# A change to a kernel

A Trainium2 kernel in raw Bass. Each change is traced through the code before it is run; then its result is given, and at the end why.

## The inputs

From the reference program:

~~~python
kernel_name = 'mk_perceiver_d1_seqx_r4_5a2f39'
~~~

The reference program's inputs, by name, type and shape:

~~~text
x: float32 [2, 256, 512]
ctx_2048: float32 [2, 4096, 512]
itok_BxS_0_1023: int32 [2, 256]
L0_xattn_W_kvc: float32 [512, 128]
L0_xattn_W_dq: float32 [512, 192]
L0_xattn_W_uq: float32 [192, 2048]
L0_xattn_W_qr: float32 [192, 1024]
L0_xattn_W_uk: float32 [128, 2048]
L0_xattn_W_kr: float32 [128, 64]
L0_xattn_W_uv: float32 [128, 2048]
L0_xattn_W_o: float32 [2048, 512]
L0_attn_Wq: float32 [512, 1024]
L0_attn_Wk: float32 [512, 512]
L0_attn_Wv: float32 [512, 512]
L0_attn_Wo: float32 [1024, 512]
L0_ffn_w_gate: float32 [1408, 512]
L0_ffn_w_up: float32 [1408, 512]
L0_ffn_w_down: float32 [512, 1408]
L0_ffn_up_reorder_index: int32 [512]
L0_ffn_down_reorder_index: int32 [1408]
~~~

## The kernel

This version passes the check below. Parts that the changes do not touch are left out, as marked.

~~~python
from contextlib import ExitStack, contextmanager
import numpy as np
import concourse.bass as bass
from concourse import mybir
F32 = mybir.dt.float32
BF16 = mybir.dt.bfloat16
I32 = mybir.dt.int32
U32 = mybir.dt.uint32
ALU = mybir.AluOpType
ACT = mybir.ActivationFunctionType
AX = mybir.AxisListType
P = 128
B, S, D = 2, 256, 512
LK = 4096
NT = B * S // P
TPB = S // P
DC = D // P
H, HD, KVC, QC, R = 16, 128, 128, 192, 64
QLO, QHI = P, QC - P
LOOKBACK = 8
WIN = LOOKBACK + 1
GQ = P // H
NG = P // GQ
GK = WIN * GQ
GN = 96
XSCALE = 1.0 / float(np.sqrt(np.float32(HD + R)))
NEG = -1e30
NH, NKV, AD = 16, 8, 64
REP = NH // NKV
SOFTCAP = 50.0
ASCALE = 256.0 ** -0.5
VW = 96
FI = 1408
FT = FI // NT
FCH = [(0, 128), (128, 128), (256, 96)]
NFC = NT * len(FCH)
FP8_MAX = 448.0
EPS = 1e-5
class Line:
    def __init__(self, name, sem, step):
        self.name, self.sem, self.step, self.n, self.base = name, sem, step, 0, 0
class Mark:
    def __init__(self, line, n, path):
        self.line, self.n, self.path = line, n, path
class Counter:
    def __init__(self, nc, es, plan):
        self.nc, self.es, self.plan = nc, es, plan
        self.new = {"K": {}, "opened": {}}
        self.lines, self.gates, self.stack, self.iters = {}, [], [], {}
        self.seen = {}
        self.eng = {"PE": nc.tensor, "ACT": nc.scalar, "DVE": nc.vector, "POOL": nc.gpsimd, "SP": nc.sync}
        self.spare = es.enter_context(nc.semaphore("s_spare"))
        for e in ("PE", "ACT", "DVE", "POOL"):
            self.line(e, 1)
    def line(self, name, step, software=False):
        assert not self.stack, "a line has to be made outside of the loops"
        ln = Line(name, self.es.enter_context(self.nc.semaphore("s_" + name)), step)
        self.lines[name] = ln
        off = 0 if software else max([k.get(name, 0) for k in self.plan["K"].values()] + [0])
        if off:
            self.nc.sync.sem_inc(ln.sem, off)
        ln.base = off
        return ln
    @property
    def path(self):
        return tuple(x[0] for x in self.stack)
    def done(self, line, ins, *gates):
        ln = self.lines[line]
        ins.then_inc(ln.sem, ln.step)
        ln.n += ln.step
        m = Mark(ln, ln.n, self.path)
        for g in gates:
            g.opened[-1][line] = m
        return m
    def wait(self, engs, *gates):
        for e in engs.split():
            for g in gates:
                for d in range(len(g.opened) - 1, -1, -1):
                    for m in g.opened[d].values():
                        self.wait_mark(e, m)
                    if g.opened[d]:
                        break
                    if d > 0:
                        for m in self.plan["opened"].get(self.stack[d - 1][0], {}).get(g.name, {}).values():
                            self.wait_mark(e, m, prev=True)
    def wait_mark(self, eng, mark, prev=False):
        key = (eng, mark.line.name, mark.path, prev)
        if self.seen.get(key, -1) >= mark.n:
            return
        self.seen[key] = mark.n
        ln = self.lines[mark.line.name]
        v = mark.n + ln.base
        active = {x[0]: x[1] for x in self.stack}
        expr = None
        for lp in mark.path:
            k = self.plan["K"].get(lp, {}).get(mark.line.name, 0)
            if lp in active:
                if k:
                    expr = active[lp] * k if expr is None else expr + active[lp] * k
            else:
                v += (self.iters[lp] - 1) * k
        if prev:
            v -= self.plan["K"].get(mark.path[-1], {}).get(mark.line.name, 0)
        self.eng[eng].wait_ge(ln.sem, v if expr is None else expr + v)
        if eng == "SP":
            self.hold(eng)
    def hold(self, *engs):
        for e in engs:
            self.eng[e].sem_inc(self.spare, 1)
    @contextmanager
    def loop(self, name, n):
# ... lines 112 to 114 left out
        with self.nc.Fori(0, n) as i:
            self.iters[name] = n
            self.stack.append((name, i))
            self.seen = {}
            for g in self.gates:
                g.opened.append({})
            yield i
            self.new["opened"][name] = {}
            for g in self.gates:
                inner = g.opened.pop()
                if inner:
# ... lines 126 to 135 left out
class Gate:
    def __init__(self, c, name):
        self.name = name
        self.opened = [{} for _ in range(len(c.stack) + 1)]
        c.gates.append(self)
class Buf:
    def __init__(self, c, name, t):
        self.c, self.name, self.t = c, name, t
        self.full, self.free = Gate(c, name + " full"), Gate(c, name + " free")
    def __getitem__(self, k):
        return self.t[k]
class Ring:
    def __init__(self, bufs):
        self.bufs, self.i, self.depth = bufs, 0, None
    def take(self):
        c = self.bufs[0].c
        if self.depth != c.path:
            self.depth, self.i = c.path, 0
        b = self.bufs[self.i % len(self.bufs)]
        self.i += 1
        return b
def build(nc, a, out, plan):
    with ExitStack() as es:
        c = Counter(nc, es, plan)
        T, A, V, G, SP = nc.tensor, nc.scalar, nc.vector, nc.gpsimd, nc.sync
        def sb(name, shape, dt=F32, scope=None):
            return Buf(c, name, (scope or es).enter_context(nc.sbuf_tensor(name, shape, dt)))
        banks = Ring([Buf(c, f"ps{i}", es.enter_context(nc.psum_tensor(f"ps{i}", [P, 512], F32))) for i in range(7)])
        psO = Buf(c, "psO", es.enter_context(nc.psum_tensor("psO", [P, 512], F32)))
        def dma_line(buf, software=False):
            ln = "d_" + buf.name
            if ln not in c.lines:
                c.line(ln, 16, software)
            return ln
        def load(buf, dst, src, eng="SP"):
            ln = dma_line(buf)
            h = c.eng[eng]
            with nc.allow_non_contiguous_dma(reason="strided weight or index layouts"):
                return c.done(ln, h.dma_start(dst, src), buf.full)
        wait, done = c.wait, c.done
        turn = [0]
        def evac(dst, dst_ap, bank, bank_ap, eng=None):
            if eng is None:
                eng = ("ACT", "DVE")[turn[0] % 2]
                turn[0] += 1
            wait(eng, bank.full)
            if eng == "ACT":
                ins = A.activation(dst_ap, bank_ap, ACT.Copy)
            else:
                ins = V.tensor_copy(dst_ap, bank_ap)
            return done(eng, ins, dst.full, bank.free)
        ident = sb("ident", [P, P])
        x1 = sb("x1", [P, NT * D])
        tab = sb("tab", [P, NT * P])
        half = sb("half", [P, 1])
        hN = sb("hN", [P, D])
        hT = sb("hT", [P, D])
        st = sb("st", [P, 12])
# ... lines 194 to 196 left out
        done("POOL", G.memset(half[:], -0.5), half.full)
        def layer_norm(xin, st=st, hN=hN):
            wait("DVE", x1.full)
            wait("POOL", half.full)
            wait("DVE", st.free)
            done("DVE", V.bn_stats(st[:, 0:6], xin), st.full)
            wait("DVE", st.full)
            c.hold("DVE")
            done("DVE", V.bn_aggr(st[:, 6:8], st[:, 0:6]), st.full)
            wait("DVE", st.full)
            done("DVE", V.tensor_scalar(st[:, 8:9], st[:, 7:8], EPS, None, ALU.add), st.full)
            wait("POOL", st.full)
            done("POOL", G.tensor_tensor(st[:, 9:10], st[:, 8:9], half[:], ALU.pow), st.full)
            wait("DVE", hN.free)
            wait("DVE", st.full)
            done("DVE", V.tensor_scalar(hN[:], xin, st[:, 6:7], st[:, 9:10], ALU.subtract, ALU.mult), hN.full, st.free, x1.free)
        def transpose_h():
            ps = banks.take()
            wait("PE", ps.free)
            wait("PE", hN.full)
            wait("PE", ident.full)
            for k in range(DC):
                ins = T.transpose(ps[:, k * P:(k + 1) * P], hN[:, k * P:(k + 1) * P], ident[:])
            done("PE", ins, ps.full, hN.free)
            wait("ACT", hT.free)
            evac(hT, hT[:], ps, ps[:], "ACT")
        def matmuls(parts, *gates):
            for o, terms in parts:
                for n, (l, rh) in enumerate(terms):
                    ins = T.matmul(o, l, rh, start=n == 0, stop=n == len(terms) - 1)
            return done("PE", ins, *gates)
        def rope(ps, heads, cs, sn, ra, rb, dst, dst_ap):
            hf = AD // 2
# ... lines 230 to 235 left out
            wait("DVE", rb.free)
            done("DVE", V.tensor_tensor(av, xv, cs.unsqueeze(1).to_broadcast([P, heads, AD]), ALU.mult), ra.full)
            for d0, s0 in ((0, hf), (hf, 0)):
                m = done("DVE", V.tensor_tensor(bv[:, :, d0:d0 + hf], xv[:, :, s0:s0 + hf],
                                              sn[:, d0:d0 + hf].unsqueeze(1).to_broadcast([P, heads, hf]), ALU.mult), rb.full, ps.free)
            wait("POOL", ra.full)
            wait("POOL", rb.full)
# ... lines 243 to 245 left out
        with ExitStack() as xs:
            xsb = lambda n, s, d=F32: sb(n, s, d, xs)
            g_lo = xsb("g_lo", [P, H * KVC])
            g_hi = xsb("g_hi", [P, H * KVC])
# ... lines 250 to 256 left out
            rt = xsb("rt", [P, WIN * 2 * R])
            segi = xsb("segi", [P, NT], I32)
            seg = xsb("seg", [P, NT + 1])
            beg = xsb("beg", [P, NT + 1])
            upos = xsb("upos", [P, NT])
            idxc = xsb("idxc", [P, 1], I32)
            idxr = xsb("idxr", [P, 1], I32)
            bstart = xsb("bstart", [P, NT + 1])
            pat = xsb("pat", [P, 2 * GK])
# ... lines 266 to 274 left out
            done("DVE", V.tensor_copy(seg[:, 0:NT], segi[:]), seg.full)
            wait("DVE", seg.full)
            done("DVE", V.tensor_copy(seg[:, NT:NT + 1], seg[:, 0:1]), seg.full)
            wait("DVE", seg.full)
            done("DVE", V.tensor_scalar(beg[:], seg[:], -float(LOOKBACK), 0.0, ALU.add, ALU.max), beg.full)
            wait("DVE", beg.full)
            done("DVE", V.tensor_scalar(beg[:], beg[:], float(LK - WIN), None, ALU.min), beg.full)
            wait("DVE", beg.full)
            done("DVE", V.tensor_tensor(upos[:], seg[:, 0:NT], beg[:, 0:NT], ALU.subtract), upos.full)
            def gather(t):
# ... lines 285 to 287 left out
                done("DVE", V.tensor_tensor(idxc[:], beg[:, bass.ds(t, 1)], bstart[:, bass.ds(t, 1)], ALU.add), idxc.full)
                done("DVE", V.tensor_copy(idxr[:], beg[:, bass.ds(t, 1)]), idxr.full)
                for buf, idx, src in ((cg, idxc, a["ctx"].rearrange("b s d -> (b s) d")), (rt, idxr, a["ktab"])):
                    ln = dma_line(buf, software=True)
                    wait("POOL", buf.free)
                    wait("POOL", idx.full)
                    c.hold("POOL")
                    done(ln, G.indirect_dma_start(buf[:], None, src, bass.IndirectOffsetOnAxis(ap=idx[:, 0:1], axis=0)),
                         buf.full, idx.free)
            gather(0)
# ... lines 298 to 309 left out
            done("DVE", V.tensor_copy(eg[:].rearrange("p (q h) -> p q h", h=H),
                                    ident[:].unsqueeze(2).to_broadcast([P, P, H])), eg.full)
            with ExitStack() as hs:
                HU = 4
# ... lines 314 to 321 left out
                with c.loop("heads", H // HU) as hi:
                    for s in range(HU):
                        w = sets[s]
                        col = hi * (HU * HD) + s * HD
                        for k, src in (("uq_lo", a["W_uq"][0:QLO, bass.ds(col, HD)]),
                                       ("uq_hi", a["W_uq"][QLO:QC, bass.ds(col, HD)]),
                                       ("uk", a["W_uk"][:, bass.ds(col, HD)]),
                                       ("uv", a["W_uv"][:, bass.ds(col, HD)]),
                                       ("wo", a["W_o"][bass.ds(col, HD), :])):
                            wait("SP", w[k].free)
                            load(w[k], w[k][:], src)
                        ps = banks.take()
                        wait("PE", ps.free)
# ... lines 335 to 379 left out
            def by_hq(buf, h0, n):
                return buf[:].rearrange("p (q h) -> p h q", h=H)[:, h0:h0 + n, :]
            with c.loop("tiles", NT) as ti:
                xin = x1[:, bass.ds(ti * D, D)]
# ... lines 384 to 387 left out
                uc = upos[:, bass.ds(ti, 1)]
                done("DVE", V.tensor_scalar(mtmp[:, 0:GK], pat[:, GK:], uc, NEG, ALU.is_gt, ALU.mult), mtmp.full)
                done("DVE", V.tensor_scalar(mtmp[:, GK:], pat[:, GK:], uc, -float(LOOKBACK), ALU.subtract, ALU.is_lt), mtmp.full)
                wait("DVE", mtmp.full)
                m1 = done("DVE", V.scalar_tensor_tensor(mtmp[:, GK:], mtmp[:, GK:], NEG, mtmp[:, 0:GK], ALU.mult, ALU.add), mtmp.full)
                wait("DVE", mtmp.full)
                done("DVE", V.tensor_tensor(msk[:, 0:GK], mtmp[:, GK:], pat[:, 0:GK], ALU.add), msk.full, mtmp.free)
                wait("PE", cg.full)
                wait("ACT DVE", kc.free)
                for s in range(WIN // 3):
# ... lines 398 to 412 left out
                    matmuls([(ps[:, 0:3 * P], [(wkvc[:, k * KVC:(k + 1) * KVC], cb[:, k * 3 * P:(k + 1) * 3 * P])
                                                   for k in range(DC)])], ps.full, cb.free)
                    src = ps[:, 0:3 * P].rearrange("p (j g q) -> p j g q", j=3, g=NG)
                    dst = kc[:, 0:NG * GK].rearrange("p (g j q) -> p j g q", g=NG, j=WIN)[:, 3 * s:3 * s + 3]
                    evac(kc, dst, ps, src, "DVE")
                wait("PE", rt.full)
                wait("ACT DVE", rtT.free)
# ... lines 420 to 462 left out
                for s in range(WIN // 3):
# ... lines 464 to 467 left out
                    done("DVE", V.tensor_tensor(kr[:, s * 3 * P:(s + 1) * 3 * P], ps[:, 0:3 * P],
                                              rtT[:, s * 3 * P:(s + 1) * 3 * P], ALU.mult), kr.full, ps.free, rtT.free)
                wait("ACT DVE", qr.free)
                wait("PE", qn.full)
# ... lines 472 to 483 left out
                def scores(n):
# ... lines 485 to 491 left out
                    p, s = pr.take(), sm.take()
                    sv = ps[:, 0:4 * GN].rearrange("p (g k) -> p g k", g=4)[:, :, 0:GK]
                    pv = p[:].rearrange("p (g k) -> p g k", g=4)
                    wait("DVE", ps.full)
                    wait("DVE", s.free)
                    wait("DVE", p.free)
                    done("DVE", V.tensor_reduce(s[:, 0:4], sv, AX.X, ALU.max), s.full)
                    wait("DVE", s.full)
                    done("DVE", V.tensor_tensor(pv, sv, s[:, 0:4].unsqueeze(2).to_broadcast([P, 4, GK]), ALU.subtract), p.full, ps.free)
                    wait("ACT", p.full)
                    done("ACT", A.activation(p[:], p[:], ACT.Exp, scale=XSCALE), p.full)
                    wait("DVE", p.full)
                    done("DVE", V.tensor_reduce(s[:, 4:8], pv, AX.X, ALU.add), s.full)
# ... lines 505 to 507 left out
                    wait("POOL", p.full)
                    done("POOL", G.tensor_tensor(pv, pv, s[:, 8:12].unsqueeze(2).to_broadcast([P, 4, GK]), ALU.mult), p.full, s.free)
                    return p
                def values(n, p):
                    ps = banks.take()
# ... lines 513 to 522 left out
                    wait("PE", q.full)
                    matmuls([(ps[:, i * P:(i + 1) * P], [(kn[:, (4 * n + i) * P:(4 * n + i + 1) * P],
                                                              q[:, i * P:(i + 1) * P])]) for i in range(4)], ps.full, q.free, kn.free)
                    evac(oc, oc[:, n * 512:(n + 1) * 512], ps, ps[:])
                def key_rows(n):
                    ps = banks.take()
                    wait("PE", ps.free)
                    for i in range(4):
                        g = 4 * n + i
                        ins = T.transpose(ps[0:GK, i * P:(i + 1) * P], kc[:, g * GK:(g + 1) * GK], ident[:])
                    done("PE", ins, ps.full, kc.free)
                    evac(kn, kn[0:GK, n * 512:(n + 1) * 512], ps, ps[0:GK, :])
                wait("ACT DVE", oc.free)
                wait("ACT DVE", kn.free)
                p0 = scores(0)
                key_rows(0)
                p1 = scores(1)
                key_rows(1)
                key_rows(2)
                wait("PE", kn.full)
                values(0, p0)
                p2 = scores(2)
                key_rows(3)
                wait("PE", kn.full)
                values(1, p1)
                p3 = scores(3)
                values(2, p2)
                values(3, p3)
                wait("PE", psO.free)
                wait("PE", oc.full)
                wait("PE", vo.full)
                ov = oc[:].rearrange("p (q h) -> p h q", h=H)
                matmuls([(psO[:], [(ov[:, h, :], vo[:, h * D:(h + 1) * D]) for h in range(H)])], psO.full, oc.free)
                wait("DVE", psO.full)
                done("DVE", V.tensor_tensor(xin, psO[:], xin, ALU.add), x1.full, psO.free)
        for e in ("PE", "ACT", "DVE", "POOL", "SP"):
            for o in ("PE", "ACT", "DVE", "POOL", "d_cg", "d_rt"):
                c.wait_mark(e, Mark(c.lines[o], c.lines[o].n, ()))
        qwg = sb("qwg", [P, DC * FI], BF16)
        qwu = sb("qwu", [P, DC * FI], BF16)
        qwd = sb("qwd", [P, NFC * D], BF16)
        wsg = sb("wsg", [P, FI])
        wsu = sb("wsu", [P, FI])
        wsd = sb("wsd", [P, D])
        identb = sb("identb", [P, P], BF16)
        ones = sb("ones", [P, P])
        done("DVE", V.tensor_copy(identb[:], ident[:]), identb.full)
        done("POOL", G.memset(ones[:], 1.0), ones.full)
        zeroed = done("POOL", G.memset(qwd[:], 0.0), qwd.full)
        def quant_scale(src, src_ap, segs, y, y_ap, s, *gates):
            rows = src_ap.shape[0]
            sv = src_ap.rearrange("p (s n) -> p s n", s=segs)
            yv = y_ap.rearrange("p (s n) -> p s n", s=segs)
            top, mul, inv, sc = (s[0:rows, i * 2:i * 2 + segs] for i in range(4))
            wait("DVE", src.full, s.free)
            done("DVE", V.tensor_reduce(top, sv, AX.X, ALU.max, apply_absolute_value=True), s.full)
            wait("DVE", s.full)
            done("DVE", V.reciprocal(inv, top), s.full)
            wait("DVE", s.full)
            done("DVE", V.tensor_scalar(mul, inv, FP8_MAX, None, ALU.mult), s.full)
            scaled = done("DVE", V.tensor_scalar(sc, top, 1.0 / FP8_MAX, None, ALU.mult), s.full)
            wait("ACT", src.full, s.full, y.free)
            for i in range(segs):
                done("ACT", A.activation(yv[:, i], sv[:, i], ACT.Copy, scale=mul[:, i:i + 1]), y.full, src.free, s.free, *gates)
            return sc
        def quant_magic(y, y_ap, m, m_ap):
            wait("DVE", y.full, m.free)
            done("DVE", V.tensor_scalar(m_ap.bitcast(U32), y_ap.bitcast(U32), 0x7F800000, 0x00400000,
                                        ALU.bitwise_and, ALU.bitwise_or), m.full)
            wait("DVE", m.full)
            done("DVE", V.tensor_scalar(m_ap, m_ap, 1.5 * 2.0 ** -6, 2.0 ** 20, ALU.max, ALU.mult), m.full)
            wait("POOL", m.full, y.full)
            done("POOL", G.tensor_tensor(y_ap, y_ap, m_ap, ALU.add), y.full)
        def quant_out(y, y_ap, m, m_ap, dst, dst_ap):
            wait("DVE", y.full, m.full, dst.free)
            done("DVE", V.tensor_tensor(dst_ap, y_ap, m_ap, ALU.subtract), dst.full, y.free, m.free)
        def diagonal(s, scale_ap, rows, dg):
            wait("DVE", dg.free, s.full, ident.full)
            done("DVE", V.tensor_scalar(dg[0:rows, 0:rows], ident[0:rows, 0:rows], scale_ap, None, ALU.mult), dg.full, s.free)
        def spread(dg, rows, dst, dst_ap):
            ps = banks.take()
            wait("PE", ps.free, dg.full, ones.full)
            matmuls([(ps[:, 0:rows], [(ones[0:rows, :], dg[0:rows, 0:rows])])], ps.full, dg.free)
            evac(dst, dst_ap, ps, ps[:, 0:rows], "ACT")
        with ExitStack() as ss:
            ssb = lambda n, s, d=F32: sb(n, s, d, ss)
            wk, wv = ssb("wk", [P, DC * NKV * AD]), ssb("wv", [P, DC * NKV * AD])
            wao = ssb("wao", [P, 8 * D])
            sn = ssb("sn", [P, NH * 2 * AD])
            kn2 = ssb("kn2", [P, NKV * P])
            sa, sbb = ssb("sa", [P, 512]), ssb("sbb", [P, 512])
            qT = ssb("qT", [P, NH * S])
            kT = ssb("kT", [P, NKV * S])
            v1 = ssb("v1", [P, TPB * NKV * VW])
            px = Ring([ssb(f"px{i}", [P, 3 * REP * P]) for i in range(2)])
            tri = ssb("tri", [P, P])
            rden = Ring([ssb(f"rden{i}", [P, 2 * REP]) for i in range(2)])
            yn = ssb("yn", [P, TPB * NH * AD])
            yT = ssb("yT", [P, NH * AD])
            wr = [ssb(f"wr{i}", [P, FI]) for i in range(4)]
            wm = ssb("wm", [P, FI])
            wsc = [ssb(f"wsc{i}", [P, 8]) for i in range(3)]
            di = [ssb(f"di{i}", [P, 1], I32) for i in range(3)]
            wb = ssb("wb", [P, FI], BF16)
            dgs = [ssb(f"dg{i}", [P, P]) for i in range(2)]
            for buf in di:
                dma_line(buf)
            for buf in wr:
                if buf is wr[len(FCH)]:
                    c.line("d_" + buf.name, 16)
                else:
                    c.line("g_" + buf.name, 16, software=True)
            load(wk, wk[:].rearrange("p (k n) -> p k n", k=DC), a["Wk"].rearrange("(k p) n -> p k n", p=P))
            load(wv, wv[:].rearrange("p (k n) -> p k n", k=DC), a["Wv"].rearrange("(k p) n -> p k n", p=P))
            load(wao, wao[:].rearrange("p (k n) -> p k n", k=8), a["Wo"].rearrange("(k p) n -> p k n", p=P))
            load(tri, tri[:], a["tri"])
            v1v = v1[:].rearrange("p (x w) -> p x w", w=VW)
            done("DVE", V.memset(v1v[:, :, AD:AD + 1], 1.0), v1.full)
            vz = done("DVE", V.memset(v1v[:, :, AD + 1:], 0.0), v1.full)
            for e in ("PE", "ACT", "DVE"):
                c.wait_mark(e, vz)
                c.wait_mark(e, zeroed)
            NPC = TPB * (len(FCH) + 1)
            def piece(b, p):
                ti, s = b * TPB + p // (len(FCH) + 1), p % (len(FCH) + 1)
                o, n = FCH[s] if s < len(FCH) else (None, P)
                return ti, o, n, wr[p % 4], wm, wsc[p % 3]
            def fetch_index(b, p):
                ti, o, n, _, _, _ = piece(b, p)
                if o is not None:
                    d = di[p % 3]
                    wait("SP", d.free)
                    load(d, d[0:n, :], a["d_idx"].rearrange("(n o) -> n o", o=1)[bass.ds(ti * FT + o, n), :])
            def fetch(b, p):
                ti, o, n, w, _, _ = piece(b, p)
                if o is None:
                    wait("SP", w.free)
                    done("d_" + w.name, SP.dma_start(w[:], a["w_down"][bass.ds(ti * P, P), :]), w.full)
                    return
                d = di[p % 3]
                wait("POOL", w.free, d.full)
                for i, src in enumerate((a["w_gate"], a["w_up"])):
                    c.hold("POOL")
                    done("g_" + w.name, G.indirect_dma_start(w[0:n, i * D:(i + 1) * D], None, src,
                                                             bass.IndirectOffsetOnAxis(ap=d[0:n, 0:1], axis=0)), w.full)
            def piece_scale(b, p):
                _, o, n, w, _, s = piece(b, p)
                ap = w[:] if o is None else w[0:n, 0:2 * D]
                quant_scale(w, ap, 1 if o is None else 2, w, ap, s, *([] if o is None else [di[p % 3].free]))
            def piece_magic(b, p):
                _, o, n, w, m, _ = piece(b, p)
                e = FI if o is None else 2 * D
                quant_magic(w, w[0:n, 0:e], m, m[0:n, 0:e])
            def piece_out(b, p):
                _, o, n, w, m, s = piece(b, p)
                e = FI if o is None else 2 * D
                quant_out(w, w[0:n, 0:e], m, m[0:n, 0:e], wb, wb[0:n, 0:e])
                for i in range(1 if o is None else 2):
                    diagonal(s, s[0:n, 6 + i:7 + i], n, dgs[i])
            def piece_transpose(b, p):
                ti, o, n, _, _, s = piece(b, p)
                if o is None:
                    spread(dgs[0], P, wsd, wsd[:, bass.ds(ti * P, P)])
                    wait("PE", wb.full, identb.full)
                    for i in range(NT):
                        ps = banks.take()
                        wait("PE", ps.free)
                        pb = ps[:].bitcast(BF16)
                        for k, (o, n) in enumerate(FCH):
                            ins = T.transpose(pb[0:n, k * P:(k + 1) * P], wb[:, i * FT + o:i * FT + o + n], identb[:])
                        done("PE", ins, ps.full, wb.free)
                        qv = qwd[:].rearrange("p (c o) -> p c o", o=D)
                        pv = pb[:, 0:3 * P].rearrange("p (s o) -> p s o", s=3)
                        evac(qwd, qv[:, 3 * i:3 * i + 2, bass.ds(ti * P, P)], ps, pv[:, 0:2, :], "ACT")
                        evac(qwd, qv[0:FCH[2][1], 3 * i + 2, bass.ds(ti * P, P)], ps, pv[0:FCH[2][1], 2, :], "ACT")
                    return
                for i, (qw, ws) in enumerate(((qwg, wsg), (qwu, wsu))):
                    spread(dgs[i], n, ws, ws[:, bass.ds(ti * FT + o, n)])
                    ps = banks.take()
                    wait("PE", ps.free, wb.full, identb.full)
                    pb = ps[:].bitcast(BF16)
                    for k in range(DC):
                        ins = T.transpose(pb[:, k * P:k * P + n], wb[0:n, i * D + k * P:i * D + (k + 1) * P], identb[0:n, 0:n])
                    done("PE", ins, ps.full, wb.free)
                    evac(qw, qw[:].rearrange("p (k m) -> p k m", k=DC)[:, :, bass.ds(ti * FT + o, n)], ps,
                         pb[:, 0:DC * P].rearrange("p (k m) -> p k m", k=DC)[:, :, 0:n], "ACT")
            with c.loop("batches", B) as b:
                def slot(k, before=lambda: None):
                    if 0 <= k - 3 < NPC:
                        piece_transpose(b, k - 3)
                    before()
                    if 0 <= k - 2 < NPC:
                        piece_out(b, k - 2)
                    if 0 <= k - 1 < NPC:
                        piece_magic(b, k - 1)
                    if k < NPC:
                        piece_scale(b, k)
                    if k + 2 < NPC:
                        fetch(b, k + 2)
                    if k + 3 < NPC:
                        fetch_index(b, k + 3)
                def project(t, between):
                    ti = b * TPB + t
                    cos, sin = tab[:, bass.ds(ti * P, AD)], tab[:, bass.ds(ti * P + AD, AD)]
                    wait("PE", hT.full, wq.full, wk.full, wv.full)
                    wait("POOL", sn.free)
                    for n in range(2):
                        ps = banks.take()
                        wait("PE", ps.free)
                        matmuls([(ps[:], [(hT[:, k * P:(k + 1) * P], wq[:, k * 1024 + n * 512:k * 1024 + (n + 1) * 512])
                                          for k in range(DC)])], ps.full, hT.free)
                        rope(ps, 8, cos, sin, sa, sbb, sn, sn[:, n * 1024:(n + 1) * 1024])
                    ps = banks.take()
                    wait("PE", ps.free)
                    matmuls([(ps[:], [(hT[:, k * P:(k + 1) * P], wk[:, k * 512:(k + 1) * 512]) for k in range(DC)])], ps.full, hT.free)
                    wait("DVE", ps.full, kn2.free)
                    kv = ps[:].rearrange("p (h d) -> p h d", h=NKV)
                    ko = kn2[:].rearrange("p (h d) -> p h d", h=NKV)
                    done("DVE", V.tensor_tensor(ko[:, :, 0:AD], kv, cos.unsqueeze(1).to_broadcast([P, NKV, AD]), ALU.mult), kn2.full)
                    for d0, s0 in ((0, AD // 2), (AD // 2, 0)):
                        done("DVE", V.tensor_tensor(ko[:, :, AD + d0:AD + d0 + AD // 2], kv[:, :, s0:s0 + AD // 2],
                                                    sin[:, d0:d0 + AD // 2].unsqueeze(1).to_broadcast([P, NKV, AD // 2]), ALU.mult), kn2.full, ps.free)
                    ps = banks.take()
                    wait("PE", ps.free)
                    matmuls([(ps[:], [(hT[:, k * P:(k + 1) * P], wv[:, k * 512:(k + 1) * 512]) for k in range(DC)])], ps.full, hT.free)
                    evac(v1, v1[:, t * (NKV * VW):(t + 1) * (NKV * VW)].rearrange("p (h w) -> p h w", w=VW)[:, :, 0:AD], ps,
                         ps[:].rearrange("p (h d) -> p h d", h=NKV), "ACT")
                    between()
                    for src, dst, quads in ((kn2, kT, 2), (sn, qT, 4)):
                        wait("PE", src.full)
                        for n in range(quads):
                            ps = banks.take()
                            wait("PE", ps.free)
                            for i in range(4):
                                ins = T.transpose(ps[:, i * P:(i + 1) * P], src[:, (4 * n + i) * P:(4 * n + i + 1) * P], ident[:])
                            done("PE", ins, ps.full, src.free)
                            evac(dst, dst[:].rearrange("p (h s) -> p h s", s=S)[:, 4 * n:4 * n + 4, t * P:(t + 1) * P], ps,
                                 ps[:].rearrange("p (h q) -> p h q", h=4))
                for p in range(3):
                    fetch_index(b, p)
                fetch(b, 0)
                fetch(b, 1)
                wait("ACT DVE", qT.free, kT.free, v1.free)
                layer_norm(x1[:, bass.ds(b * (TPB * D), D)])
                transpose_h()
                def second_norm():
                    layer_norm(x1[:, bass.ds(b * (TPB * D) + D, D)])
                    transpose_h()
                project(0, second_norm)
                slot(0)
                project(1, lambda: None)
                slot(1)
                wait("PE", qT.full)
# ... lines 776 to 778 left out
                def att_scores(kh):
# ... lines 780 to 798 left out
                    for d in (d0, d1):
                        done("POOL", G.tensor_tensor(d, d, tri[:].unsqueeze(1).to_broadcast([P, REP, P]), ALU.mult), x.full)
                    return x
                def att_values(kh, x):
                    y = banks.take()
# ... lines 804 to 813 left out
                    wait("DVE", rd.free)
                    yv = y[:, 0:2 * REP * VW].rearrange("p (t r w) -> p t r w", t=TPB, w=VW)
                    done("DVE", V.reciprocal(rd[:], y[:, AD:AD + (2 * REP - 1) * VW + 1:VW]), rd.full)
                    wait("DVE", rd.full)
                    done("DVE", V.tensor_tensor(
                        yn[:].rearrange("p (t r w) -> p t r w", t=TPB, w=AD)[:, :, kh * REP:(kh + 1) * REP, :], yv[:, :, :, 0:AD],
                        rd[:].rearrange("p (t r) -> p t r", t=TPB).unsqueeze(3).to_broadcast([P, TPB, REP, AD]), ALU.mult), yn.full, y.free, rd.free)
                xs_ = {0: att_scores(0)}
                for kh in range(NKV):
                    def step(kh=kh):
                        if kh + 1 < NKV:
                            xs_[kh + 1] = att_scores(kh + 1)
                        att_values(kh, xs_[kh])
                    slot(TPB + kh, step)
                slot(TPB + NKV)
                assert TPB + NKV - 3 >= NPC - 1
                wait("PE", yn.full)
                wait("PE", wao.full)
                for qt in range(TPB):
                    wait("ACT DVE", yT.free)
                    for n in range(2):
                        ps = banks.take()
                        wait("PE", ps.free)
                        for i in range(4):
                            o = qt * NH * AD + (4 * n + i) * P
                            ins = T.transpose(ps[:, i * P:(i + 1) * P], yn[:, o:o + P], ident[:])
                        done("PE", ins, ps.full, yn.free)
                        evac(yT, yT[:, n * 512:(n + 1) * 512], ps, ps[:])
                    wait("PE", psO.free)
                    wait("PE", yT.full)
                    matmuls([(psO[:], [(yT[:, k * P:(k + 1) * P], wao[:, k * D:(k + 1) * D]) for k in range(8)])], psO.full, yT.free)
                    xo = x1[:, bass.ds(b * (TPB * D) + qt * D, D)]
                    wait("DVE", psO.full)
                    done("DVE", V.tensor_tensor(xo, psO[:], xo, ALU.add), x1.full, psO.free)
        for e in ("PE", "ACT", "DVE", "POOL", "SP"):
            for o in ("PE", "ACT", "DVE", "POOL"):
                c.wait_mark(e, Mark(c.lines[o], c.lines[o].n, ()))
        TU = 2
        tiles = [dict(
            st=sb(f"st_{u}", [P, 12]), hN=sb(f"hN_{u}", [P, D]), xq=sb(f"xq_{u}", [P, D], BF16),
            xm=sb(f"xm_{u}", [P, D]), xs=sb(f"xs_{u}", [P, 8]), xqT=sb(f"xqT_{u}", [P, D], BF16),
            g=[sb(f"g{i}_{u}", [P, FT]) for i in range(NT)], t=[sb(f"t{i}_{u}", [P, FT]) for i in range(NT)],
            tops=sb(f"tops_{u}", [P, NT]), ts=sb(f"ts_{u}", [P, 4]),
            tq=[sb(f"tq{i}_{u}", [P, FT], BF16) for i in range(NT)],
            tqT=[sb(f"tqT{i}_{u}", [P, len(FCH) * P], BF16) for i in range(NT)],
            ot=sb(f"ot_{u}", [P, D])) for u in range(TU)]
        for tile in tiles:
            c.line("d_" + tile["ot"].name, 16)
            for b_ in tile["tqT"]:
                zeroed = done("POOL", G.memset(b_[:], 0.0), b_.full)
        for e in ("ACT", "DVE"):
            c.wait_mark(e, zeroed)
        wait("DVE", x1.full)
        def ffn(ti, w):
            xin = x1[:, bass.ds(ti * D, D)]
            hN, xq, xm, xs, xqT, ts, ot = (w[k] for k in ("hN", "xq", "xm", "xs", "xqT", "ts", "ot"))
            layer_norm(xin, w["st"], hN)
            yield
            quant_scale(hN, hN[:], 1, hN, hN[:], xs)
            yield
            quant_magic(hN, hN[:], xm, xm[:])
            yield
            quant_out(hN, hN[:], xm, xm[:], xq, xq[:])
            ps = banks.take()
            wait("PE", ps.free, xq.full, identb.full)
            pb = ps[:].bitcast(BF16)
            for k in range(DC):
                ins = T.transpose(pb[:, k * P:(k + 1) * P], xq[:, k * P:(k + 1) * P], identb[:])
            done("PE", ins, ps.full, xq.free)
            wait("ACT", xqT.free)
            evac(xqT, xqT[:], ps, pb[:, 0:D], "ACT")
            yield
            wait("PE", xqT.full, qwg.full, qwu.full)
            for i, (g, t) in enumerate(zip(w["g"], w["t"])):
                o = i * FT
                pg, pu = banks.take(), banks.take()
                for ps, qw in ((pg, qwg), (pu, qwu)):
                    wait("PE", ps.free)
                    matmuls([(ps[:, 0:FT], [(xqT[:, k * P:(k + 1) * P], qw[:, k * FI + o:k * FI + o + FT]) for k in range(DC)])],
                            ps.full, xqT.free)
                wait("ACT", pg.full, xs.full, g.free)
                done("ACT", A.activation(g[:], pg[:, 0:FT], ACT.Copy, scale=xs[:, 6:7]), g.full, pg.free, xs.free)
                wait("DVE", pu.full, wsu.full, xs.full, t.free)
                done("DVE", V.scalar_tensor_tensor(t[:], pu[:, 0:FT], xs[:, 6:7], wsu[:, o:o + FT], ALU.mult, ALU.mult),
                     t.full, pu.free, xs.free)
                wait("POOL", g.full, wsg.full)
                done("POOL", G.tensor_tensor(g[:], g[:], wsg[:, o:o + FT], ALU.mult), g.full)
            yield
            tops = w["tops"]
            wait("DVE", tops.free)
            for i, (g, t) in enumerate(zip(w["g"], w["t"])):
                wait("ACT", g.full)
                done("ACT", A.activation(g[:], g[:], ACT.Silu), g.full)
                wait("DVE", g.full, t.full)
                done("DVE", V.tensor_tensor(t[:], t[:], g[:], ALU.mult), t.full, g.free)
                wait("DVE", t.full)
                done("DVE", V.tensor_reduce(tops[:, i:i + 1], t[:], AX.X, ALU.max, apply_absolute_value=True), tops.full)
            yield
            wait("DVE", tops.full, ts.free)
            done("DVE", V.tensor_reduce(ts[:, 0:1], tops[:], AX.X, ALU.max), ts.full, tops.free)
            wait("DVE", ts.full)
            done("DVE", V.reciprocal(ts[:, 3:4], ts[:, 0:1]), ts.full)
            wait("DVE", ts.full)
            done("DVE", V.tensor_scalar(ts[:, 1:2], ts[:, 3:4], FP8_MAX, None, ALU.mult), ts.full)
            done("DVE", V.tensor_scalar(ts[:, 2:3], ts[:, 0:1], 1.0 / FP8_MAX, None, ALU.mult), ts.full)
            for t in w["t"]:
                wait("ACT", ts.full, t.full)
                done("ACT", A.activation(t[:], t[:], ACT.Copy, scale=ts[:, 1:2]), t.full, ts.free)
# ... lines 922 to 941 left out
            wait("DVE", psO.full, ts.full, wsd.full, ot.free)
            done("DVE", V.scalar_tensor_tensor(ot[:], psO[:], ts[:, 2:3], wsd[:], ALU.mult, ALU.mult), ot.full, psO.free, ts.free)
            wait("POOL", ot.full)
            done("POOL", G.tensor_tensor(ot[:], ot[:], xin, ALU.add), ot.full)
# ... lines 946 to 951 left out
        for tile in tiles:
            ln = c.lines["d_" + tile["ot"].name]
            c.wait_mark("SP", Mark(ln, ln.n, ()))
        return c.new
def constants():
    f = np.float32
    half = R // 2
    inv = (1.0 / 10000.0 ** (np.arange(half, dtype=np.float64) / half)).astype(f)
    ang = (np.arange(LK, dtype=f)[:, None] * inv).astype(f)
    cos, sin = np.cos(ang), np.sin(ang)
    ktab = np.concatenate([cos, cos, -sin, sin], axis=1).astype(f)
    q = np.arange(P)
    own = np.where((np.arange(GK)[None, :] % GQ) == (q[:, None] % GQ), 0.0, NEG)
    place = np.broadcast_to(np.arange(GK) // GQ, (P, GK))
    tiles = np.minimum(np.arange(NT + 1), NT) % NT
    return {
        "eye": np.eye(P, dtype=f),
        "tri": np.triu(np.ones((P, P), f)),
# ... lines 970 to 974 left out
NAMES = {
# ... lines 976 to 982 left out
def kernel(**inputs):
# ... lines 984 to 987 left out
    def program(plan):
        nc = bacc.Bacc("TRN2", target_bir_lowering=False, num_devices=1)
        a = {k[3:]: nc.dram_tensor(k, v.shape, mybir.dt.from_np(v.dtype), kind="ExternalInput").ap()
             for k, v in arrays.items()}
        out = nc.dram_tensor("out_0", (B, S, D), F32, kind="ExternalOutput").ap()
        return nc, build(nc, a, out, plan)
    _, plan = program({"K": {}, "opened": {}})
    nc, _ = program(plan)
    r = run(nc, [arrays], core_ids=[0])
    return r.results[0]["out_0"]
~~~

## The check

Each version is built for the chip and then run in the instruction-level simulator with its race detector on. The run must end, and the outputs must be finite and agree with the reference within bounds. A version can fail by a data race, a semaphore race, a deadlock, NaN or inf, wrong values, a read of memory that it has not written, or a refusal by the build. The simulator fills memory that was never written with NaN and refuses most reads of bytes that still belong to an earlier tile.

## Change 1, to the kernel above

~~~diff
--- before.py
+++ after.py
@@ -569,10 +569,9 @@
         done("DVE", V.tensor_copy(identb[:], ident[:]), identb.full)
         done("POOL", G.memset(ones[:], 1.0), ones.full)
         zeroed = done("POOL", G.memset(qwd[:], 0.0), qwd.full)
-        def quant_scale(src, src_ap, segs, y, y_ap, s, *gates):
+        def quant_top(src, src_ap, segs, s):
             rows = src_ap.shape[0]
             sv = src_ap.rearrange("p (s n) -> p s n", s=segs)
-            yv = y_ap.rearrange("p (s n) -> p s n", s=segs)
             top, mul, inv, sc = (s[0:rows, i * 2:i * 2 + segs] for i in range(4))
             wait("DVE", src.full, s.free)
             done("DVE", V.tensor_reduce(top, sv, AX.X, ALU.max, apply_absolute_value=True), s.full)
@@ -580,11 +579,15 @@
             done("DVE", V.reciprocal(inv, top), s.full)
             wait("DVE", s.full)
             done("DVE", V.tensor_scalar(mul, inv, FP8_MAX, None, ALU.mult), s.full)
-            scaled = done("DVE", V.tensor_scalar(sc, top, 1.0 / FP8_MAX, None, ALU.mult), s.full)
+            done("DVE", V.tensor_scalar(sc, top, 1.0 / FP8_MAX, None, ALU.mult), s.full)
+        def quant_scale(src, src_ap, segs, y, y_ap, s, *gates):
+            rows = src_ap.shape[0]
+            sv = src_ap.rearrange("p (s n) -> p s n", s=segs)
+            yv = y_ap.rearrange("p (s n) -> p s n", s=segs)
+            mul = s[0:rows, 2:2 + segs]
             wait("ACT", src.full, s.full, y.free)
             for i in range(segs):
                 done("ACT", A.activation(yv[:, i], sv[:, i], ACT.Copy, scale=mul[:, i:i + 1]), y.full, src.free, s.free, *gates)
-            return sc
         def quant_magic(y, y_ap, m, m_ap):
             wait("DVE", y.full, m.free)
             done("DVE", V.tensor_scalar(m_ap.bitcast(U32), y_ap.bitcast(U32), 0x7F800000, 0x00400000,
@@ -665,6 +668,9 @@
                     c.hold("POOL")
                     done("g_" + w.name, G.indirect_dma_start(w[0:n, i * D:(i + 1) * D], None, src,
                                                              bass.IndirectOffsetOnAxis(ap=d[0:n, 0:1], axis=0)), w.full)
+            def piece_top(b, p):
+                _, o, n, w, _, s = piece(b, p)
+                quant_top(w, w[:] if o is None else w[0:n, 0:2 * D], 1 if o is None else 2, s)
             def piece_scale(b, p):
                 _, o, n, w, _, s = piece(b, p)
                 ap = w[:] if o is None else w[0:n, 0:2 * D]
@@ -711,12 +717,14 @@
                     if 0 <= k - 3 < NPC:
                         piece_transpose(b, k - 3)
                     before()
+                    if 0 <= k - 1 < NPC:
+                        piece_scale(b, k - 1)
                     if 0 <= k - 2 < NPC:
                         piece_out(b, k - 2)
+                    if k < NPC:
+                        piece_top(b, k)
                     if 0 <= k - 1 < NPC:
                         piece_magic(b, k - 1)
-                    if k < NPC:
-                        piece_scale(b, k)
                     if k + 2 < NPC:
                         fetch(b, k + 2)
                     if k + 3 < NPC:
@@ -869,6 +877,7 @@
             hN, xq, xm, xs, xqT, ts, ot = (w[k] for k in ("hN", "xq", "xm", "xs", "xqT", "ts", "ot"))
             layer_norm(xin, w["st"], hN)
             yield
+            quant_top(hN, hN[:], 1, xs)
             quant_scale(hN, hN[:], 1, hN, hN[:], xs)
             yield
             quant_magic(hN, hN[:], xm, xm[:])
~~~

### Trace

1. The diff, hunk by hunk.
 - `quant_scale` is split. `quant_top(src, src_ap, segs, s)` keeps the DVE reduce, reciprocal and two `tensor_scalar`s on `s`. `quant_scale` keeps the ACT copies, takes `mul = s[0:rows, 2:2 + segs]` and returns nothing.
 - `piece_top` is new and works on `wr[p % 4]` and `wsc[p % 3]`.
 - `slot(k)` becomes: transpose(k-3), before, scale(k-1), out(k-2), top(k), magic(k-1), fetch(k+2), fetch_index(k+3). The scaling of piece k moves from slot k to slot k+1.
 - `ffn` calls `quant_top` and then `quant_scale` on `hN` and `xs`.

2. Operands. `top, mul, inv, sc` were columns 0, 2, 4 and 6 onwards, so `2:2 + segs` is the old `mul`. `diagonal` reads `6 + i` directly and `ffn` reads `xs[:, 6:7]`; no printed caller uses the removed return value. Engines and dtypes stay the same, and no tile is added.

3. `ffn`. The two calls are adjacent and emit the old instruction order: DVE `src.full, s.free` first, ACT `src.full, s.full, y.free` after. Nothing changes there.

4. Does `wsc[p % 3]` last long enough? Top(3) in slot 3 writes `wsc[0]`. Piece 0 was scaled in slot 1 (ACT mark on `s.free`), and its `diagonal`s ran in slot 2 (DVE mark). `wait("DVE", src.full, s.free)` covers both. At slot 4, top(4) writes `wsc[1]`, scale(3) reads `wsc[0]` and out(2) reads `wsc[2]`: three separate buffers.

5. Can scale(k-1) overwrite `w` in place while the DVE reduce of top(k-1) reads it? The ACT wait on `s.full` holds the mark of the last `tensor_scalar` of top(k-1), which follows the reduce through DVE waits on `s.full`. That read is finished.

6. `wr` and `wm`. Fetch(k+2) writes `wr[(k+2) % 4]`, the buffer of piece k-2. Out(k-2) is still earlier in the same slot and marks `y.free` from DVE. Fetch(4) in slot 2 waits for out(0) of slot 2, which itself waited for the POOL add and, through magic, the ACT copies. `wm` is read by out(k-2) and then written by magic(k-1), with `m.free` between them. Magic(k-1) waits on `y.full`, which carries the ACT mark made earlier in the slot. Both buffers are ordered.

7. `di[p % 3]`. This buffer's free gate is marked in only one place: `piece_scale` passes `*([] if o is None else [di[p % 3].free])`, and the ACT copy marks it. The writer is `fetch_index`: `wait("SP", d.free)` then `load(d, ...)`. The readers are the two `indirect_dma_start`s in `fetch`. The gate means: ACT waited for `w.full` from the gathers, hence the gathers have read their indices.
 Old order: scale(k) in slot k, then fetch_index(k+3) in slot k. The mark for piece k existed at the wait.
 New order: fetch_index(k+3) in slot k, scale(k) in slot k+1. Is the wait then built from an older mark?

8. By hand for batch 0. NPC = 2 * 4 = 8; pieces 3 and 7 are `w_down` pieces with no index.
 - Before the slots: fetch_index(0), (1), (2) load `di0`, `di1`, `di2`; fetch(0) and fetch(1) put gathers on POOL.
 - Slot 0: top(0), fetch(2), fetch_index(3), which does nothing.
 - Slot 1: scale(0) marks `di0.free`; top(1); magic(0); fetch(3) is the SP load of `wr3`; fetch_index(4) uses `di[4 % 3]` = `di1`. Scale(1), which would mark `di1.free`, comes in slot 2.
 - Slot 2: scale(1); fetch_index(5) uses `di2`, whose scale(2) comes in slot 3. Same condition.
 - Slot 3: fetch_index(6) uses `di0`; piece 3 has no index and scale(0) was marked in slot 1. This one is covered.
 - Slot 4: fetch_index(7) does nothing.
 Pieces 4 and 5 are affected in each batch.

9. What does `wait("SP", di1.free)` emit in slot 1? `g.opened[-1]` for the loop is empty, so the code takes `self.plan["opened"]` with `prev=True`. The target is last trip's scale(4) mark, which SP's earlier previous-trip waits on ACT already cover, so `wait_mark` returns at `seen` and emits nothing new. On trip 0 that target is at or below the ACT count before the loop; on trip 1 it is the previous batch's mark. Neither says anything about this batch's gather of piece 1.

10. Could another SP wait close it? Within the trip SP issues load `di0`, `di1`, `di2`, then the `wr3` wait (`w.free`, again a previous-trip mark), load `wr3`, then load `di1` again. SP waits on neither `d_di1` nor `g_wr1`. PE, ACT and DVE waits do not hold SP. So nothing orders the second load of `di1` after the gathers that read `di1`, or even after the first load of `di1`. The Trainium skill's page "DMA: Bandwidth & Descriptors" states that two DMAs through one engine or queue are not ordered, and that the completion semaphore is the ordering available. The two loads write the same 128 words of `di1` (rows 0 to 127), at `a["d_idx"]` offsets of different tiles.

11. Consequences on trip 0. POOL still has the `memset` of `qwd` and others ahead of its gathers, while SP can run ahead. The gather for piece 1 may then read piece 4's indices and fetch wrong weight columns. There is also a semaphore side: POOL's wait for the first 16 on `d_di1` can be filled partly by the second load's increments, which the same skill page warns of for two in-flight DMAs sharing a semaphore. Both follow from the same missing order. The conflicting write to `di1` precedes the second load's completion increment, so the data conflict is met first, though a detector could name the semaphore instead.

12. Deadlock? Waits in a slot refer to earlier program positions: scale(k-1) to top(k-1) and the gathers, magic(k-1) to scale(k-1). No cycle appears. Last trips: scale(7) in slot 8, magic(7) in slot 8, out(7) in slot 9, transpose(7) in slot 10, which is `TPB + NKV`; all pieces complete.

13. Weighing. The fault is the early reload of `di1` in slot 1 and of `di2` in slot 2: the `di.free` mark moved behind the wait that needs it. It is present on every schedule as an unordered overlap and comes on the first batch. A data race on the index buffer is the forecast; a semaphore race on `d_di1` is the close second, with wrong values behind both.

Verdict before the run: it fails with a data race (chance of passing: 4 in 100).

### Result

The version failed with a data race.

~~~text
RaceCondition: Single-core race (core 0)
WRITE(di1) without proper synchronization with prior op WRITE(di1) that updates s_d_di1 to 48, but this WRITE only waited on s_d_di1 >= 0. Both are SDMA packets (numbered per (queue, engine) ring, over the whole run, in the order their producers registered them): prior is packets on HWDGE queue of SP (qSPDynamicHW) engines 0,1,2,3,4,5,6,7,8,9,10,11,12,13,14,15 (#99 on engine 0); current is packets on HWDGE queue of SP (qSPDynamicHW) engines 0,1,2,3,4,5,6,7,8,9,10,11,12,13,14,15 (#102 on engine 0): same ring (engine 0), but no packet from #99 up to (not including) #102 carries DMB or WB, and a  [cut]
Prior Instruction I-1562 :  SP DMACopy out=[dt.int32@di1_set:[[1, 128], [1, 1]], R64[SP_bcreg0_lo:SP_bcreg0_hi]] in=[dt.int32@in_d_idx_set:R[SP_tmp_1560][[1, 128], [1, 1]], R64[SP_bcreg0_lo:SP_bcreg0_hi]] queue=qSPDynamicHW mode=Copy oob_is_err=True cce_op=AluOpType.bypass single_packet=False ant_dge_precooked=True  update:S[s_d_di1]+=16
Current Instruction I-2159 :  SP DMACopy out=[dt.int32@di1_set:[[1, 128], [1, 1]], R64[SP_bcreg0_lo:SP_bcreg0_hi]] in=[dt.int32@in_d_idx_set:R[SP_tmp_2157][[1, 128], [1, 1]], R64[SP_bcreg0_lo:SP_bcreg0_hi]] queue=qSPDynamicHW mode=Copy oob_is_err=True cce_op=AluOpType.bypass single_packet=False ant_dge_precooked=True  update:S[s_d_di1]+=16
~~~

## Trying a fix

Steps 7 to 10 found it: the message's two WRITE(di1) are `fetch_index` 1 and 4. 48 is base 32 plus the first load's 16; the cut text reports wait 0. A repair needs `di.free` marked before `fetch_index`; `piece_top` already waits for the gathers.

~~~diff
--- before.py
+++ after.py
@@ -570,10 +570,10 @@
         done("POOL", G.memset(ones[:], 1.0), ones.full)
         zeroed = done("POOL", G.memset(qwd[:], 0.0), qwd.full)
-        def quant_top(src, src_ap, segs, s):
+        def quant_top(src, src_ap, segs, s, *gates):
             rows = src_ap.shape[0]
             sv = src_ap.rearrange("p (s n) -> p s n", s=segs)
             top, mul, inv, sc = (s[0:rows, i * 2:i * 2 + segs] for i in range(4))
             wait("DVE", src.full, s.free)
-            done("DVE", V.tensor_reduce(top, sv, AX.X, ALU.max, apply_absolute_value=True), s.full)
+            done("DVE", V.tensor_reduce(top, sv, AX.X, ALU.max, apply_absolute_value=True), s.full, *gates)
             wait("DVE", s.full)
             done("DVE", V.reciprocal(inv, top), s.full)
@@ -581,5 +581,5 @@
             done("DVE", V.tensor_scalar(mul, inv, FP8_MAX, None, ALU.mult), s.full)
             done("DVE", V.tensor_scalar(sc, top, 1.0 / FP8_MAX, None, ALU.mult), s.full)
-        def quant_scale(src, src_ap, segs, y, y_ap, s, *gates):
+        def quant_scale(src, src_ap, segs, y, y_ap, s):
             rows = src_ap.shape[0]
             sv = src_ap.rearrange("p (s n) -> p s n", s=segs)
@@ -588,5 +588,5 @@
             wait("ACT", src.full, s.full, y.free)
             for i in range(segs):
-                done("ACT", A.activation(yv[:, i], sv[:, i], ACT.Copy, scale=mul[:, i:i + 1]), y.full, src.free, s.free, *gates)
+                done("ACT", A.activation(yv[:, i], sv[:, i], ACT.Copy, scale=mul[:, i:i + 1]), y.full, src.free, s.free)
         def quant_magic(y, y_ap, m, m_ap):
             wait("DVE", y.full, m.free)
@@ -671,9 +671,10 @@
             def piece_top(b, p):
                 _, o, n, w, _, s = piece(b, p)
-                quant_top(w, w[:] if o is None else w[0:n, 0:2 * D], 1 if o is None else 2, s)
+                quant_top(w, w[:] if o is None else w[0:n, 0:2 * D], 1 if o is None else 2, s,
+                          *([] if o is None else [di[p % 3].free]))
             def piece_scale(b, p):
                 _, o, n, w, _, s = piece(b, p)
                 ap = w[:] if o is None else w[0:n, 0:2 * D]
-                quant_scale(w, ap, 1 if o is None else 2, w, ap, s, *([] if o is None else [di[p % 3].free]))
+                quant_scale(w, ap, 1 if o is None else 2, w, ap, s)
             def piece_magic(b, p):
                 _, o, n, w, m, _ = piece(b, p)
~~~

The reduce of `piece_top(k)` follows the DVE wait on both gathers of piece k, which POOL issued after waiting for the index load. `fetch_index(k+3)` then makes SP wait for that DVE mark, so data and semaphore increments are both ordered. No `done` count is added, and every new wait points to earlier program positions. The remaining risk is a second fault around the moved scaling, though `wr`, `wm` and `wsc` trace clean. Chance of passing: 91 in 100.

The patched version passed the check.

The run confirms that the new slot order passes once the index buffers are freed by the DVE reduce; the patched version was not run on a chip. The patch cures the fault and keeps the moved scaling. The refill now waits for the reduce as well as the gathers; marking `d.free` on the gathers in `fetch` is an untested alternative. The 32 in "base 32" rests on left-out loop lines, so it is likely. The wait of 0 stands in the printed part of the message (`only waited on s_d_di1 >= 0`), not in the part that is cut.

## Why change 1 failed

The deciding rule comes from the message and the Trainium skill's page "DMA: Bandwidth & Descriptors": a DMA write is not ordered after an earlier DMA write, even in one ring. For two loads on SP's queue, as here, the second has to follow the completion of the first, through a wait or a chain of waits.

Before the change, the ACT mark of scale(k), made earlier in the slot of the reload, supplied that chain.

A chip can be harmed: gather 1 may read piece 4's indices, and mixed increments may release it early (not run).

The trace in hindsight. Steps 7 to 10 decided it, and they hold: the mark's new position, the slot-by-slot list, the `prev=True` target and the lack of another SP wait.

Recounted: NPC = 2 * 4 = 8, `di1` is reloaded in slot 1 and `di2` in slot 2, both loads of `di1` cover 128 rows, and transpose(7) comes in slot 10.

The result settles which report comes first, left open in step 11: write against write. The early gather release and the read of piece 4's indices were not shown by a run. Step 11 is wrong in one detail: the gathers index `axis=0`, so a wrong index fetches wrong rows of `w_gate` and `w_up`, not columns. The `di2` case of step 8 is the same fault, and the patched version lacks it too, since top(2) marks that gate before `fetch_index(5)` in slot 2. Step 12's claim of no deadlock agrees with the passing run, which keeps the new slot order.

To carry over. When a pipeline stage moves to a later slot, list every free mark it makes and check that each refill waiting on that gate still comes after the mark for the buffer's last use. For a buffer's first refill in a trip, if it comes before the buffer's first use in that trip, that is the previous trip's mark. Otherwise the wait uses an older mark. Unless another wait orders the refill after the readers, the mark can move to an earlier stage that already waits for them, the refill can move later, or the buffer count can grow.
